# A change to a kernel

A Trainium2 kernel in raw Bass. Each change is traced through the code before it is run; then its result is given, and at the end why.

## The inputs

From the reference program:

~~~python
kernel_name = 'mk_seq_postln_d1_jaxref_r8_07f90b'
~~~

The reference program's inputs, by name, type and shape:

~~~text
L0_attn_x: float32 [16, 256, 128]
L0_attn_Wq: float32 [128, 128]
L0_attn_Wk: float32 [128, 128]
L0_attn_Wv: float32 [128, 128]
L0_attn_Wo: float32 [128, 128]
L0_attn_W_gamma: float32 [2, 64]
L0_attn_b_gamma: float32 [2, 64]
L0_attn_W_lambda: float32 [2, 64]
L0_attn_b_lambda: float32 [2, 64]
L0_ffn_w_gate: float32 [352, 128]
L0_ffn_w_up: float32 [352, 128]
L0_ffn_w_down: float32 [128, 352]
~~~

## The kernel

This version passes the check below. Parts that the changes do not touch are left out, as marked.

~~~python
from contextlib import ExitStack
import concourse.bass as bass
from concourse import mybir
ALU = mybir.AluOpType
ACT = mybir.ActivationFunctionType
AX = mybir.AxisListType
F32 = mybir.dt.float32
I32 = mybir.dt.int32
BF16 = mybir.dt.bfloat16
P = 128
BATCH, T, D = 16, 256, 128
H, DK = 2, 64
FF = 352
BLK = 16
TILES = BATCH * T // P
GT = 4
GW = GT * P
GROUPS = TILES // GT
SEQ = GW // T
PT = 2
PAIRS = TILES // PT
CH = [(0, P), (P, P), (2 * P, FF - 2 * P)]
FB = FF // BLK
DB = D // BLK
HW = PT * FF
NW = HW + PT * D
HB = HW // BLK
NB = NW // BLK
LN_EPS = 1e-5
NORM_MAX = 1e12
# ... lines 31 to 39 left out
MID = P // 2 - 1
MARKS = 2 * GT
# ... lines 42 to 45 left out
def postln_block(nc, xT_d, x_d, wqkv_d, wo_d, gates_d, wg_d, wu_d, wd_d, const_d, out_d):
    ctx = ExitStack()
    with ctx:
# ... lines 49 to 52 left out
        wqkv = sb("wqkv", [P, 3, P])
        wo = sb("wo", [P, P])
# ... lines 55 to 57 left out
        ident, head_ones, causal = consts[:, 0, :], consts[:, 1, :], consts[:, 2, :]
# ... lines 59 to 61 left out
        zero = sb("zero", [P, 1])
        half = sb("half", [P, GT])
        eps = sb("eps", [P, GT])
# ... lines 65 to 73 left out
        wdT = sb("wdT", [P, 3, P + 2])
        wd_sum = sb("wd_sum", [P, 3])
        xT = sb("xT", [P, GROUPS, GW])
        x = sb("x", [P, TILES, P])
        x1 = x
        q_sb = sb("q_sb", [P, 2, GW])
        v_sb = sb("v_sb", [P, 2, GW])
        k_sq = sb("k_sq", [P, GW])
        ss_log = sb("ss_log", [P, GW])
        k_rn = sb("k_rn", [P, GW])
        kn = sb("kn", [P, 2, GW])
        e_lam = sb("e_lam", [P, GW])
        e_gam = sb("e_gam", [P, GW])
        one_plus = sb("one_plus", [P, GW])
        inv_rho = sb("inv_rho", [P, GW])
        log_inv = sb("log_inv", [P, GW])
        rho = sb("rho", [P, GW])
        cum = sb("cum", [P, GW])
        cent = sb("cent", [P, GW])
        gap_tail = sb("gap_tail", [P, SEQ])
        gap = sb("gap", [P, SEQ])
        cum_max = sb("cum_max", [P, P])
        marks = sb("marks", [P, GROUPS * MARKS])
# ... lines 97 to 108 left out
        fall = sb("fall", [P, 2, GW])
        wr = sb("wr", [P, GW])
        u_sb = sb("u_sb", [P, 2, SEQ, 3, P])
        uT = sb("uT", [P, 2, SEQ, 3, P])
        a_sb = sb("a_sb", [P, 2, 2 * SEQ, 3, P])
        yT = sb("yT", [P, 2, GW])
        res = sb("res", [P, 2, GT, P])
        stats = sb("stats", [P, GT, 6])
        mv = sb("mv", [P, 2, GT, 2])
        var_eps = sb("var_eps", [P, 2, GT])
        rstd = sb("rstd", [P, 2, GT])
# ... lines 120 to 128 left out
        h_sum = sb("h_sum", [P, PT, FF])
# ... lines 130 to 134 left out
        silu = sb("silu", [P, 2, PT, FF])
        hqT = sb("hqT", [P, 2, PT, 3, P])
        res2 = sb("res2", [P, 2, PT, P + 2])
        squares = sb("squares", [P, PT, P])
        sum_sq = sb("sum_sq", [P, 2, PT])
        var_eps2 = sb("var_eps2", [P, PT])
        rstd2 = sb("rstd2", [P, 2, PT])
# ... lines 142 to 165 stand in the diff
            x_normed h_normed x_stepped h_stepped h_based x_summed h_summed x_rounded h_rounded x_quantised h_quantised h_turned h_copied down
            res2_done squared2 eps2_added rstd2_done shift2_done normed2
            stored_a stored_b
            marked spanned reached gate_reached judged counted far_known
            slow_x slow_proj slow_sq slow_ss slow_log slow_rn slow_kn slow_exp slow_plus slow_inv slow_rho
            slow_wr slow_zero slow_sel slow_rows slow_in slow_state slow_prod slow_sum slow_y slow_out
            slow_res slow_stat slow_agg slow_eps slow_pow slow_shift slow_x1""".split()
        S = {n: sem(n) for n in names}
        first_run = {}
        def after(eng, name, count):
            if isinstance(count, int) and count <= 0:
                return
            eng.wait_ge(S[name], count + first_run.get(name, 0))
        def cols(buf, p):
            return buf[:, p, :]
# ... lines 181 to 186 left out
        def over_tile_blocks(scales):
            n = scales.shape[-1] // PT
            return tiles(scales).unsqueeze(3).to_broadcast([P, PT, n, BLK])
        def over_blocks(scales):
            n = scales.shape[-1]
            return scales.unsqueeze(2).to_broadcast([P, n, BLK])
        def all_steps(eng, step, step2):
            for j in range(4):
                step(j, j % 2, j // 2)
# ... lines 196 to 206 stand in the diff
        def ffn_steps(eng, step, first=0):
            for j in range(first, 8):
                step(j, j % 2, j // 2)
            with eng.Fori(4, PAIRS // 2) as i:
                step(2 * i, 0, i)
                step(2 * i + 1, 1, i)
            for j in range(PAIRS, PAIRS + 6):
                step(j, j % 2, j // 2)
        def live2(j, lag):
            return not isinstance(j, int) or lag <= j < PAIRS + lag
        def batch(j):
            return (0 if live2(j, 2) else HW), (NW if live2(j, 0) else HW)
        def second_run(eng, step):
# ... lines 220 to 239 left out
        def _(sp):
# ... lines 241 to 251 left out
            sp.dma_start(xT[:, 2:GROUPS, :].rearrange("p g t -> p (g t)"), xT_d[:, 2 * GW:]).then_inc(S["loaded_xr"], 16)
            sp.dma_start(wo[:, :], wo_d).then_inc(S["loaded_wo"], 16)
            sp.dma_start(x[:, :, :], x_d.rearrange("(t p) d -> p t d", p=P)).then_inc(S["loaded_xtok"], 16)
            def step(j, p, i):
                if not live2(j, 6):
                    return
                g = j - 6
                after(sp, "normed2", g + 1)
                dst = out_d[bass.ts(g, PT * P), :].rearrange("(t p) d -> p t d", p=P)
                sp.dma_start(dst, y_out[:, p]).then_inc(S[("stored_a", "stored_b")[p]], 16)
            ffn_steps(sp, step)
            sp.wait_ge(S["stored_a"], 8 * PAIRS)
            sp.wait_ge(S["stored_b"], 8 * PAIRS)
            with if_too_far(sp):
                sp.dma_start(x[:, :, :], x_d.rearrange("(t p) d -> p t d", p=P)).then_inc(S["slow_x"], 16)
                second_run(sp, step)
                sp.wait_ge(S["stored_a"], 16 * PAIRS)
                sp.wait_ge(S["stored_b"], 16 * PAIRS)
        @block.tensor
        def _(pe):
            pe.wait_ge(S["loaded_w"], 32)
            pe.wait_ge(S["loaded_c"], 16)
# ... lines 274 to 341 stand in the diff
                    pe.wait_ge(S["q_copied"], GROUPS)
                    for part in range(2):
                        for c, (_, rows) in enumerate(CH):
# ... lines 345 to 369 stand in the diff
                    after(pe, "x_quantised", g + 1)
                    after(pe, "x_copied", g)
                    after(pe, "h_copied", 2 * (g - 4) + 1)
                    for t in range(PT):
                        mm = pe.transpose(ps_xt[:, t * P:(t + 1) * P], b_q[:, q, HW + t * P:HW + (t + 1) * P], ident)
                    mm.then_inc(S["x_turned"], 1)
                def turn_h(t):
                    for c, (at, rows) in enumerate(CH):
                        mm = pe.transpose(ps_ht[0:rows, t, c * P:(c + 1) * P],
                                          b_q[:, p, t * FF + at:t * FF + at + rows], ident)
                    mm.then_inc(S["h_turned"], 1)
                def up(t):
                    return pe.matmul(ps_up[o][:, t, :], xqT[:, o, t, :], wuT[:, :], start=True, stop=True)
                if isinstance(j, int) and j == 1:
                    turn_x(0, 0)
                if live2(j, 1):
# ... lines 386 to 388 left out
                    for t in range(PT):
                        mm = pe.matmul(ps_g[:, t, :], xqT[:, o, t, :], wgT[:, :], start=True, stop=True)
                    mm.then_inc(S["gate_up"], 1)
# ... lines 392 to 410 left out
                if live2(j, 4):
                    g = j - 4
                    after(pe, "h_copied", 2 * (g + 1))
                    for t in range(PT):
# ... lines 415 to 417 left out
                        mm = pe.matmul(ps_dn[:, t, 0:P], ident,
# ... lines 419 to 422 left out
            with if_too_far(pe):
                pe.wait_ge(S["slow_x"], 16)
                with pe.Fori(0, GROUPS) as g:
# ... lines 426 to 429 left out
                    pe.matmul(ps[:, 2, :], wqkv[:, 2, :], rhs, start=True, stop=True).then_inc(S["slow_proj"], 1)
                    pe.wait_ge(S["slow_sq"], g + 1)
                    pe.matmul(ps[:, 3, :], head_ones, k_sq[:, :], start=True, stop=True).then_inc(S["slow_ss"], 1)
                    with pe.Fori(0, DK) as n:
                        pe.wait_ge(S["slow_sel"], g * DK + n + 1)
                        pe.wait_ge(S["slow_prod"], g * DK + n + 1)
                        pe.matmul(ps[:, 4, :], row_sel[:, :], v_sb[:, 0, :], start=True, stop=True)
                        pe.matmul(ps[:, 5, :], row_sel[:, :], q_sb[:, 0, :], start=True, stop=True).then_inc(S["slow_rows"], 1)
                    pe.wait_ge(S["slow_y"], g + 1)
                    for t in range(GT):
                        mm = pe.matmul(ps[:, 6, t * P:(t + 1) * P], yT[:, 0, t * P:(t + 1) * P], wo[:, :],
                                       start=True, stop=True, skip_group_check=True)
                    mm.then_inc(S["slow_out"], 1)
                pe.wait_ge(S["slow_x1"], GROUPS + 1)
                second_run(pe, step2)
        @block.scalar
        def _(act):
# ... lines 447 to 460 stand in the diff
                                         bias=gates[:, 1:2]).then_inc(S["lam_exp"], 1)
                    after(act, "inv_done", g)
                    nc.scalar.activation(e_gam[:, :], cols(kn, o), ACT.Exp, scale=neg_gates[:, 2:3],
# ... lines 464 to 524 stand in the diff
                    after(act, "x_turned", g + 1)
                    after(act, "gate_up", 2 * (g - 1))
                    nc.scalar.copy(xqT[:, q].rearrange("p t k -> p (t k)"), ps_xt).then_inc(S["x_copied"], 1)
                if isinstance(j, int) and j == 1:
                    copy_x(0, 0)
                if live2(j, 5):
# ... lines 531 to 533 left out
                    nc.scalar.copy(res2[:, o], ps_dn).then_inc(S["res2_done"], 1)
                if live2(j, 0):
                    after(act, "x_normed", j + 1)
                    after(act, "x_rounded", j)
                    nc.scalar.activation(x_step[:, :], x_norm[:, :], ACT.Square, scale=STEP_GAIN).then_inc(S["x_stepped"], 1)
# ... lines 539 to 543 left out
                if live2(j, 2):
# ... lines 545 to 550 left out
                    nc.scalar.activation(h_magic[:, :, :], h_step[:, :, :], ACT.Identity,
                                         bias=step_base[:, 0:1]).then_inc(S["h_based"], 1)
# ... lines 553 to 564 left out
                if live2(j, 5):
                    g = j - 5
                    after(act, "res2_done", g + 1)
                    for t in range(PT):
                        sq = nc.scalar.activation(squares[:, t, :], res2[:, o, t, 0:P], ACT.Square, scale=ROOT_P,
                                                  bias=res2[:, o, t, P + 1:P + 2], accum_out=sum_sq[:, o, t:t + 1])
                    sq.then_inc(S["squared2"], 1)
                if live2(j, 6):
# ... lines 573 to 575 left out
                    for t in range(PT):
                        last = nc.scalar.activation(y_out[:, p, t, :], res2[:, p, t, 0:P], ACT.Identity,
                                                    scale=rstd2[:, p, t:t + 1], bias=shift2[:, p, t:t + 1])
                    last.then_inc(S["normed2"], 1)
            all_steps(act, step, step2)
            with if_too_far(act):
                nc.scalar.preload_act_table_set("natural_log_exp_and_others")
                with act.Fori(0, GROUPS) as g:
# ... lines 584 to 591 left out
                    nc.scalar.activation(k_rn[:, :], ss_log[:, :], ACT.Exp, scale=-0.5,
                                         bias=norm_bias[:, 0:1]).then_inc(S["slow_rn"], 1)
                    act.wait_ge(S["slow_kn"], g + 1)
                    nc.scalar.activation(e_lam[:, :], kn[:, 0, :], ACT.Exp, scale=gates[:, 0:1], bias=gates[:, 1:2])
                    nc.scalar.activation(e_gam[:, :], kn[:, 0, :], ACT.Exp, scale=neg_gates[:, 2:3],
                                         bias=neg_gates[:, 3:4]).then_inc(S["slow_exp"], 1)
# ... lines 598 to 600 left out
        def _(dve):
# ... lines 602 to 633 left out
            def judge_reach():
                dve.wait_ge(S["marked"], GROUPS)
# ... lines 636 to 639 left out
                v.tensor_tensor(s3[:, :, 1], m3[:, :, 1], m3[:, :, 0], ALU.subtract).then_inc(S["spanned"], 1)
                v.tensor_reduce(reach[:, 1:2], m3[:, :, 1], AX.X, ALU.max).then_inc(S["reached"], 1)
                dve.wait_ge(S["spanned"], 1)
                v.tensor_reduce(reach[:, 0:1], spans[:, :], AX.X, ALU.max).then_inc(S["reached"], 1)
                s4 = spans[:, :].rearrange("p (s h) -> p s h", h=4)
                v.tensor_tensor(m4[:, :, 0], s4[:, :, 1], s4[:, :, 2], ALU.add).then_inc(S["spanned"], 1)
                dve.wait_ge(S["spanned"], 2)
                v.tensor_reduce(reach[:, 2:3], m4[:, :, 0], AX.X, ALU.max).then_inc(S["reached"], 1)
                v.tensor_tensor(abs_gates[:, :], gates[:, :], neg_gates[:, :], ALU.max).then_inc(S["gate_reached"], 1)
                dve.wait_ge(S["gate_reached"], 1)
                v.tensor_tensor(gate_reach[:, 0:1], abs_gates[:, 0:1], gates[:, 1:2], ALU.add)
                v.tensor_tensor(gate_reach[:, 1:2], abs_gates[:, 2:3], gates[:, 3:4], ALU.subtract).then_inc(S["gate_reached"], 1)
                dve.wait_ge(S["gate_reached"], 2)
                v.tensor_reduce(reach[:, 3:4], gate_reach[:, :], AX.X, ALU.max).then_inc(S["reached"], 1)
                dve.wait_ge(S["reached"], 4)
                v.tensor_tensor(reach[:, :], reach[:, :], reach_gain[:, :], ALU.mult).then_inc(S["reached"], 1)
                dve.wait_ge(S["reached"], 5)
# ... lines 657 to 682 stand in the diff
                    after(dve, "fall_done", g + 1)
# ... lines 684 to 715 stand in the diff
                        dve.wait_ge(S["loaded_xtok"], 16)
                    after(dve, "o_proj", g + 1)
# ... lines 718 to 760 stand in the diff
                        v.tensor_scalar(wdT[:, 0:2, at], wd_sum[:, 0:2], gain, None, ALU.mult)
                        mean = v.tensor_scalar(wdT[0:CH[2][1], 2, at:at + 1], wd_sum[0:CH[2][1], 2:3], gain, None,
                                               ALU.mult)
                    mean.then_inc(S["w_mean"], 1)
            def step2(j, p, i):
                o = p ^ 1
                if isinstance(j, int) and j < 6 and j % 2 == 0:
                    dve.wait_ge(S["x1_done"], j // 2 + 1)
                if isinstance(j, int) and j == 5:
                    dve.wait_ge(S["x1_done"], GROUPS)
                if live2(j, 2):
# ... lines 772 to 774 left out
                    v.tensor_tensor(ps_up[p], silu[:, p], ps_up[p], ALU.mult).then_inc(S["hidden"], 1)
# ... lines 776 to 832 left out
            with if_too_far(dve):
                v.memset(one_plus[:, :], 0.0).then_inc(S["slow_prod"], 1)
                with dve.Fori(0, GROUPS) as g:
# ... lines 836 to 850 left out
                    with dve.Fori(0, DK) as n:
# ... lines 852 to 854 left out
                        for s in range(SEQ):
                            seq = slice(s * T, (s + 1) * T)
# ... lines 857 to 862 left out
                        v.tensor_tensor(y_sum[:, :], y_sum[:, :], cent[:, :], ALU.add).then_inc(S["slow_sum"], 1)
                    dve.wait_ge(S["slow_sum"], (g + 1) * (DK + 1))
                    v.tensor_scalar(yT[:, 0, :], y_sum[:, :], -1.0, None, ALU.mult).then_inc(S["slow_y"], 1)
                    dve.wait_ge(S["slow_out"], g + 1)
                    v.tensor_tensor(res[:, 0].rearrange("p t d -> p (t d)"),
                                    x[:, bass.ts(g, GT), :].rearrange("p t d -> p (t d)"), ps[:, 6, :],
                                    ALU.add).then_inc(S["slow_res"], 1)
                    dve.wait_ge(S["slow_res"], g + 1)
                    for t in range(GT):
                        st = v.bn_stats(stats[:, t, :], res[:, 0, t, :])
                    st.then_inc(S["slow_stat"], 1)
                    dve.wait_ge(S["slow_stat"], g + 1)
                    v.memset(far[:, :], 0.0)
                    for t in range(GT):
                        st = v.bn_aggr(mv[:, 0, t, :], stats[:, t, :])
                    st.then_inc(S["slow_agg"], 1)
                    dve.wait_ge(S["slow_x1"], g + 2)
                dve.wait_ge(S["slow_x1"], GROUPS + 1)
                second_run(dve, step2)
        @block.gpsimd
        def _(pool):
            gp = nc.gpsimd
# ... lines 885 to 910 stand in the diff
                if isinstance(j, int) and j == 1:
                    pool.wait_ge(S["w_cc"], 1)
                    gp.tensor_tensor(wt_flat, wc_flat, w_flat, ALU.add).then_inc(S["w_sum"], 1)
                if isinstance(j, int) and j == 2:
                    pool.wait_ge(S["w_sum"], 1)
                    gp.tensor_tensor(w_flat, wt_flat, wc_flat, ALU.subtract).then_inc(S["w_rnd"], 1)
                if isinstance(j, int) and j == 3:
                    pool.wait_ge(S["w_rnd"], 1)
                    pool.wait_ge(S["w_sc"], 1)
                    gp.tensor_tensor(blocks(wq_flat), blocks(w_flat), over_blocks(w_scale[:, :]), ALU.mult).then_inc(S["w_qd"], 1)
            def step2(j, p, i):
                o = p ^ 1
                if live2(j, 3):
                    g = j - 3
                    after(pool, "h_summed", g + 1)
                    after(pool, "h_quantised", g)
                    gp.tensor_tensor(h_round[:, :], h_magic[:, :, :].rearrange("p t f -> p (t f)"),
                                     h_sum[:, :, :].rearrange("p t f -> p (t f)"), ALU.subtract).then_inc(S["h_rounded"], 1)
                    after(pool, "h_rounded", g + 1)
                    after(pool, "h_turned", 2 * (g - 1))
                    gp.tensor_tensor(blocks(b_q[:, o, 0:HW]), blocks(h_round[:, :]),
                                     over_blocks(block_scale[:, o, 0:HB]), ALU.mult).then_inc(S["h_quantised"], 1)
                if live2(j, 0):
                    after(pool, "x_rounded", j + 1)
                    after(pool, "x_turned", j - 1)
                    gp.tensor_tensor(blocks(b_q[:, p, HW:NW]), blocks(x_round[:, p]),
                                     over_blocks(block_scale[:, p, HB:NB]), ALU.mult).then_inc(S["x_quantised"], 1)
                if live2(j, 6):
                    g = j - 6
                    after(pool, "squared2", g + 1)
                    after(pool, "normed2", g - 1)
                    gp.tensor_tensor(var_eps2[:, :], sum_sq[:, p, :], eps[:, 0:PT], ALU.add).then_inc(S["eps2_added"], 1)
                    after(pool, "eps2_added", g + 1)
                    gp.tensor_tensor(rstd2[:, p, :], var_eps2[:, :], half[:, 0:PT], ALU.pow).then_inc(S["rstd2_done"], 1)
                    after(pool, "rstd2_done", g + 1)
                    gp.tensor_tensor(shift2[:, p, :], res2[:, p, :, P], rstd2[:, p, :],
                                     ALU.mult).then_inc(S["shift2_done"], 1)
# ... lines 948 to 1003 left out
~~~

## The check

Each version is built for the chip and then run in the instruction-level simulator with its race detector on. The run must end, and the outputs must be finite and agree with the reference within bounds. A version can fail by a data race, a semaphore race, a deadlock, NaN or inf, wrong values, a read of memory that it has not written, or a refusal by the build. The simulator fills memory that was never written with NaN and refuses most reads of bytes that still belong to an earlier tile.

## Change 1, to the kernel above

~~~diff
--- before.py
+++ after.py
@@ -142,24 +142,24 @@
         shift2 = sb("shift2", [P, 2, PT])
         y_out = sb("y_out", [P, 2, PT, P])
         ps = ctx.enter_context(nc.psum_tensor("ps", [P, 8, 512], F32))
-        ps_k, ps_q, ps_v = ps[:, 0, :], ps[:, 1, :], ps[:, 2, :]
+        ps_k, ps_q, ps_v = ps[:, 0, :], ps[:, 1, :], ps[:, 7, :]
         ps_ss = ps_q
-        ps_u = [ps[:, 3, 0:3 * P], ps[:, 4, 0:3 * P]]
-        ps_y = ps[:, 3, :]
-        ps_o = ps[:, 4, :]
-        ps_a = [ps[:, b, 0:3 * P] for b in (5, 6, 7, 2)]
+        ps_u = [ps[:, 2, 0:3 * P], ps[:, 3, 0:3 * P]]
+        ps_y = ps[:, 2, :]
+        ps_o = ps[:, 3, :]
+        ps_a = ps[:, 4:8, 0:3 * P]
         ps_g = ps[:, 0:2, 0:FF]
-        ps_up = [ps[:, 2:4, 0:FF], ps[:, 4:6, 0:FF]]
-        ps_max = [ps[:, b, FF:FF + NB] for b in (2, 4)]
-        ps_inv = [ps[:, b, FF + NB:FF + 2 * NB] for b in (2, 4)]
+        ps_up = [ps[:, 4:6, 0:FF], ps[:, 2:4, 0:FF]]
+        ps_max = [ps[:, b, FF:FF + NB] for b in (4, 2)]
+        ps_inv = [ps[:, b, FF + NB:FF + 2 * NB] for b in (4, 2)]
         ps_ht = ps[:, 6:8, 0:3 * P]
         ps_xt = ps[:, 6, 0:PT * P]
         ps_dn = ps[:, 7, 0:PT * (P + 2)].rearrange("p (t n) -> p t n", t=PT)
         names = """loaded_w loaded_wo loaded_c loaded_x0 loaded_x1 loaded_xr loaded_xtok loaded_ffn pads setup
-            k_proj q_proj v_proj k_summed scored u_turned y_summed o_proj
+            k_proj q_proj v_proj k_summed scored0 scored1 u_turned y_summed o_proj
             q_copied k_squared ss_logged k_rnormed lam_exp gam_exp inv_logged rho_done fall_done grow_done
-            anchored crossed u_copied
-            k_normed plus_one inv_done cum_done centred tailed gapped written u_grown u_moved v_copied masked y_done
+            anchored crossed0 crossed1 u_copied
+            k_normed plus_one inv_done cum_done centred tailed gapped written u_grown u_moved v_copied masked0 masked1 y_done
             res_done stat_done agg_done eps_added rstd_done shifted x1_done
             w_amax w_sc w_pd w_iv w_nrm w_ex w_cc w_sum w_rnd w_qd w_turned w_copied wd_summed w_mean
             x_turned x_copied gate_up siluted hidden amaxed scaled padded inverted
@@ -196,11 +196,12 @@
             with eng.Fori(2, GROUPS // 2) as i:
                 step(2 * i, 0, i)
                 step(2 * i + 1, 1, i)
-            step2(0, 0, 0)
             step(GROUPS, 0, GROUPS // 2)
             step(GROUPS + 1, 1, GROUPS // 2)
+            step(GROUPS + 2, 0, GROUPS // 2 + 1)
+            step2(0, 0, 0)
             step2(1, 1, 0)
-            step(GROUPS + 2, 0, GROUPS // 2 + 1)
+            step(GROUPS + 3, 1, GROUPS // 2 + 1)
             ffn_steps(eng, step2, 2)
         def live(j, lag):
             return not isinstance(j, int) or lag <= j < GROUPS + lag
@@ -274,68 +275,79 @@
             def scores(g, p, s):
                 after(pe, "v_copied", g + 1)
                 after(pe, "q_copied", g + 1)
+                after(pe, ("crossed0", "crossed1")[s], g)
                 for hd in range(H):
                     n, rows = H * s + hd, slice(DK * hd, DK * hd + DK)
-                    after(pe, "crossed", 4 * (g - 1) + n + 1)
-                    pe.matmul(ps_a[n][:, 0:2 * P], v_sb[rows, p, s * T:s * T + P],
+                    pe.matmul(ps_a[:, n, 0:2 * P], v_sb[rows, p, s * T:s * T + P],
                               q_sb[rows, p, s * T:(s + 1) * T], start=True, stop=True)
                 for hd in range(H):
                     n, rows = H * s + hd, slice(DK * hd, DK * hd + DK)
-                    pe.matmul(ps_a[n][:, 2 * P:3 * P], v_sb[rows, p, s * T + P:(s + 1) * T],
-                              q_sb[rows, p, s * T + P:(s + 1) * T], start=True, stop=True).then_inc(S["scored"], 1)
+                    mm = pe.matmul(ps_a[:, n, 2 * P:3 * P], v_sb[rows, p, s * T + P:(s + 1) * T],
+                                   q_sb[rows, p, s * T + P:(s + 1) * T], start=True, stop=True)
+                mm.then_inc(S[("scored0", "scored1")[s]], 1)
             def step(j, p, i):
                 o = p ^ 1
-                if live(j, 0):
-                    g = j
-                    if isinstance(j, int) and j < 3:
-                        pe.wait_ge(S[("loaded_x0", "loaded_x1", "loaded_xr")[j]], 16)
+                if live(j, 3):
+                    g = j - 3
+                    after(pe, "u_moved", g + 1)
+                    for s in range(SEQ):
+                        after(pe, ("y_done", "res_done")[s], g)
+                        for b in range(3):
+                            mm = pe.transpose(ps_u[s][:, b * P:(b + 1) * P], u_sb[:, o, s, b, :], ident)
+                        mm.then_inc(S["u_turned"], 1)
+                if live(j, 1):
+                    g = j - 1
                     rhs = xT[:, bass.ds(g, 1), :].rearrange("p g t -> p (g t)")
-                    after(pe, "k_normed", g)
-                    pe.matmul(ps_k, wqkv[:, 1, :], rhs, start=True, stop=True).then_inc(S["k_proj"], 1)
+                    after(pe, "ss_logged", g + 1)
+                    pe.matmul(ps_q, wqkv[:, 0, :], rhs, start=True, stop=True).then_inc(S["q_proj"], 1)
                 if live(j, 2):
                     g = j - 2
+                    scores(g, p, 0)
+                if live(j, 3):
+                    g = j - 3
                     after(pe, "u_copied", 2 * (g + 1))
-                    after(pe, "crossed", 4 * (g + 1))
+                    after(pe, "crossed0", g + 1)
+                    after(pe, "crossed1", g + 1)
                     for s in range(SEQ):
                         for hd in range(H):
                             rows = slice(DK * hd, DK * hd + DK)
                             n = H * s + hd
-                            pe.matmul(ps_y[rows, s * T:s * T + P], uT[:, p, s, 0, rows], a_sb[:, p, n, 0, :],
+                            pe.matmul(ps_y[rows, s * T:s * T + P], uT[:, o, s, 0, rows], a_sb[:, o, n, 0, :],
                                       start=True, stop=True, skip_group_check=True)
-                            pe.matmul(ps_y[rows, s * T + P:(s + 1) * T], uT[:, p, s, 1, rows], a_sb[:, p, n, 1, :],
+                            pe.matmul(ps_y[rows, s * T + P:(s + 1) * T], uT[:, o, s, 1, rows], a_sb[:, o, n, 1, :],
                                       start=True, stop=False, skip_group_check=True)
-                            mm = pe.matmul(ps_y[rows, s * T + P:(s + 1) * T], uT[:, p, s, 2, rows],
-                                           a_sb[:, p, n, 2, :], start=False, stop=True, skip_group_check=True)
+                            mm = pe.matmul(ps_y[rows, s * T + P:(s + 1) * T], uT[:, o, s, 2, rows],
+                                           a_sb[:, o, n, 2, :], start=False, stop=True, skip_group_check=True)
                     mm.then_inc(S["y_summed"], 1)
+                if live(j, 0):
+                    g = j
+                    if isinstance(j, int) and j < 3:
+                        pe.wait_ge(S[("loaded_x0", "loaded_x1", "loaded_xr")[g]], 16)
+                    rhs = xT[:, bass.ds(g, 1), :].rearrange("p g t -> p (g t)")
+                    after(pe, "k_normed", g)
+                    pe.matmul(ps_k, wqkv[:, 1, :], rhs, start=True, stop=True).then_inc(S["k_proj"], 1)
+                if live(j, 3):
+                    g = j - 3
+                    if isinstance(j, int) and j == 3:
+                        pe.wait_ge(S["loaded_wo"], 16)
+                    after(pe, "y_done", g + 1)
+                    for t in range(GT):
+                        mm = pe.matmul(ps_o[:, t * P:(t + 1) * P], yT[:, o, t * P:(t + 1) * P], wo[:, :],
+                                       start=True, stop=True, skip_group_check=True)
+                    mm.then_inc(S["o_proj"], 1)
                 if live(j, 1):
-                    scores(j - 1, o, 0)
+                    g = j - 1
+                    rhs = xT[:, bass.ds(g, 1), :].rearrange("p g t -> p (g t)")
+                    after(pe, "crossed1", g)
+                    pe.matmul(ps_v, wqkv[:, 2, :], rhs, start=True, stop=True).then_inc(S["v_proj"], 1)
                 if live(j, 0):
                     g = j
                     after(pe, "k_squared", g + 1)
                     after(pe, "q_copied", g)
                     pe.matmul(ps_ss, head_ones, k_sq[:, :], start=True, stop=True).then_inc(S["k_summed"], 1)
-                if live(j, 2):
-                    g = j - 2
-                    if isinstance(j, int) and j == 2:
-                        pe.wait_ge(S["loaded_wo"], 16)
-                    after(pe, "y_done", g + 1)
-                    for t in range(GT):
-                        mm = pe.matmul(ps_o[:, t * P:(t + 1) * P], yT[:, p, t * P:(t + 1) * P], wo[:, :],
-                                       start=True, stop=True, skip_group_check=True)
-                    mm.then_inc(S["o_proj"], 1)
                 if live(j, 1):
-                    scores(j - 1, o, 1)
-                if live(j, 0):
-                    g = j
-                    after(pe, "ss_logged", g + 1)
-                    pe.matmul(ps_q, wqkv[:, 0, :], rhs, start=True, stop=True).then_inc(S["q_proj"], 1)
-                if live(j, 1):
-                    after(pe, "u_moved", j)
-                    for s in range(SEQ):
-                        after(pe, ("y_done", "res_done")[s], j - 1)
-                        for b in range(3):
-                            mm = pe.transpose(ps_u[s][:, b * P:(b + 1) * P], u_sb[:, o, s, b, :], ident)
-                        mm.then_inc(S["u_turned"], 1)
+                    g = j - 1
+                    scores(g, o, 1)
                 if isinstance(j, int) and j == GROUPS:
                     pe.wait_ge(S["w_qd"], 1)
                     pe.wait_ge(S["k_normed"], GROUPS)
@@ -345,25 +357,22 @@
                             mm = pe.transpose(ps[:, part, c * P:c * P + rows], w_q[0:rows, 3 * part + c, :],
                                               ident[0:rows, 0:rows])
                     mm.then_inc(S["w_turned"], 1)
-                if live(j, 0):
-                    g = j
-                    after(pe, "crossed", 4 * g)
-                    pe.matmul(ps_v, wqkv[:, 2, :], rhs, start=True, stop=True).then_inc(S["v_proj"], 1)
-                if isinstance(j, int) and j == GROUPS:
-                    pe.wait_ge(S["crossed"], 4 * (GROUPS - 1) + 1)
+                if isinstance(j, int) and j == GROUPS + 1:
+                    pe.wait_ge(S["crossed1"], GROUPS)
                     wq_cols = w_q[:, :, :].rearrange("p c k -> p (c k)")
                     for c, (at, rows) in enumerate(CH):
-                        mm = pe.transpose(ps[0:rows, 5, c * P:(c + 1) * P],
+                        mm = pe.transpose(ps[0:rows, 7, c * P:(c + 1) * P],
                                           wq_cols[:, 6 * P + at:6 * P + at + rows], ident)
                     mm.then_inc(S["w_turned"], 1)
             def step2(j, p, i):
                 o = p ^ 1
                 if isinstance(j, int) and j == 1 and not first_run:
-                    pe.wait_ge(S["crossed"], 4 * GROUPS)
-                    pe.wait_ge(S["y_done"], GROUPS)
+                    pe.wait_ge(S["crossed0"], GROUPS)
+                    pe.wait_ge(S["crossed1"], GROUPS)
                     pe.wait_ge(S["w_copied"], 2)
                 if isinstance(j, int) and j == 2 and not first_run:
                     pe.wait_ge(S["res_done"], GROUPS)
+                    pe.wait_ge(S["y_done"], GROUPS)
                     pe.wait_ge(S["w_copied"], 3)
                     pe.wait_ge(S["w_mean"], 1)
                 def turn_x(g, q):
@@ -447,14 +456,35 @@
             nc.scalar.preload_act_table_set("natural_log_exp_and_others")
             act.wait_ge(S["loaded_w"], 32)
             act.wait_ge(S["setup"], 1)
-            def cross(g, p, units):
-                for n in units:
-                    after(act, "masked", 4 * g + n + 1)
-                    nc.scalar.copy(a_sb[:, p, n, 1, :], ps_a[n][:, P:2 * P]).then_inc(S["crossed"], 1)
+            def cross(g, p, s):
+                after(act, ("masked0", "masked1")[s], g + 1)
+                after(act, "y_summed", g - 1)
+                nc.scalar.copy(a_sb[:, p, H * s:H * s + H, 1, :],
+                               ps_a[:, H * s:H * s + H, P:2 * P]).then_inc(S[("crossed0", "crossed1")[s]], 1)
             def step(j, p, i):
                 o = p ^ 1
+                if live(j, 3):
+                    g = j - 3
+                    after(act, "y_done", g - 1)
+                    nc.scalar.activation(cols(fall, o), cent[:, :], ACT.Exp, scale=-1.0,
+                                         bias=zero[:, 0:1]).then_inc(S["fall_done"], 1)
+                    after(act, "y_summed", g - 1)
+                    for s in range(SEQ):
+                        after(act, "u_turned", 2 * g + s + 1)
+                        nc.scalar.copy(uT[:, o, s].rearrange("p b t -> p (b t)"), ps_u[s]).then_inc(S["u_copied"], 1)
+                if live(j, 2):
+                    g = j - 2
+                    after(act, "inv_logged", g + 1)
+                    after(act, "written", g)
+                    nc.scalar.activation(rho[:, :], log_inv[:, :], ACT.Exp, scale=-1.0,
+                                         bias=zero[:, 0:1]).then_inc(S["rho_done"], 1)
+                    cross(g, p, 1)
                 if live(j, 1):
                     g = j - 1
+                    after(act, "q_proj", g + 1)
+                    after(act, "scored0", g - 1)
+                    after(act, "scored1", g - 1)
+                    nc.scalar.copy(cols(q_sb, o), ps_q).then_inc(S["q_copied"], 1)
                     after(act, "k_normed", g + 1)
                     after(act, "plus_one", g)
                     nc.scalar.activation(e_lam[:, :], cols(kn, o), ACT.Exp, scale=gates[:, 0:1],
@@ -464,61 +494,44 @@
                                          bias=neg_gates[:, 3:4]).then_inc(S["gam_exp"], 1)
                 if live(j, 2):
                     g = j - 2
-                    after(act, "y_done", g - 1)
-                    nc.scalar.activation(cols(fall, p), cent[:, :], ACT.Exp, scale=-1.0,
-                                         bias=zero[:, 0:1]).then_inc(S["fall_done"], 1)
-                if live(j, 1):
-                    g = j - 1
-                    after(act, "q_proj", g + 1)
-                    after(act, "scored", 4 * (g - 1))
-                    nc.scalar.copy(cols(q_sb, o), ps_q).then_inc(S["q_copied"], 1)
-                if live(j, 1):
-                    g = j - 1
-                    after(act, "inv_done", g + 1)
-                    after(act, "cum_done", g)
-                    nc.scalar.activation(log_inv[:, :], inv_rho[:, :], ACT.Ln, bias=zero[:, 0:1]).then_inc(S["inv_logged"], 1)
-                if live(j, 0):
-                    after(act, "k_proj", j + 1)
-                    after(act, "k_summed", j)
-                    nc.scalar.activation(k_sq[:, :], ps_k, ACT.Square).then_inc(S["k_squared"], 1)
-                if live(j, 1):
-                    g = j - 1
-                    after(act, "inv_logged", g + 1)
-                    after(act, "written", g)
-                    nc.scalar.activation(rho[:, :], log_inv[:, :], ACT.Exp, scale=-1.0,
-                                         bias=zero[:, 0:1]).then_inc(S["rho_done"], 1)
                     after(act, "centred", g + 1)
                     after(act, "u_grown", g)
                     nc.scalar.activation(grow[:, :], cent[:, :], ACT.Exp, bias=zero[:, 0:1]).then_inc(S["grow_done"], 1)
                     after(act, "gapped", g + 1)
                     after(act, "u_moved", g)
                     nc.scalar.activation(anchor[:, :], gap[:, :], ACT.Exp, bias=zero[:, 0:1]).then_inc(S["anchored"], 1)
-                    after(act, "y_summed", g - 1)
-                    cross(g, o, (0, 1))
+                if live(j, 0):
+                    g = j
+                    after(act, "k_proj", g + 1)
+                    after(act, "k_summed", g)
+                    nc.scalar.activation(k_sq[:, :], ps_k, ACT.Square).then_inc(S["k_squared"], 1)
+                if live(j, 1):
+                    g = j - 1
+                    after(act, "inv_done", g + 1)
+                    after(act, "cum_done", g)
+                    nc.scalar.activation(log_inv[:, :], inv_rho[:, :], ACT.Ln, bias=zero[:, 0:1]).then_inc(S["inv_logged"], 1)
                 if live(j, 0):
                     g = j
                     after(act, "k_summed", g + 1)
                     nc.scalar.activation(ss_log[:, :], ps_ss, ACT.Ln, scale=LOG_GAIN,
                                          bias=log_floor[:, 0:1]).then_inc(S["ss_logged"], 1)
+                if live(j, 2):
+                    g = j - 2
+                    cross(g, p, 0)
+                if live(j, 0):
+                    g = j
                     after(act, "ss_logged", g + 1)
                     after(act, "k_normed", g)
                     nc.scalar.activation(k_rn[:, :], ss_log[:, :], ACT.Exp, scale=-0.5,
                                          bias=norm_bias[:, 0:1]).then_inc(S["k_rnormed"], 1)
-                if live(j, 1):
-                    cross(j - 1, o, (2, 3))
-                if live(j, 1):
-                    g = j - 1
-                    after(act, "y_summed", g - 1)
-                    for s in range(SEQ):
-                        after(act, "u_turned", 2 * g + s + 1)
-                        nc.scalar.copy(uT[:, o, s].rearrange("p b t -> p (b t)"), ps_u[s]).then_inc(S["u_copied"], 1)
                 if isinstance(j, int) and j == GROUPS:
                     act.wait_ge(S["w_turned"], 1)
                     nc.scalar.copy(wgT[:, :], ps[:, 0, 0:FF]).then_inc(S["w_copied"], 1)
                     nc.scalar.copy(wuT[:, :], ps[:, 1, 0:FF]).then_inc(S["w_copied"], 1)
+                if isinstance(j, int) and j == GROUPS + 1:
                     act.wait_ge(S["w_turned"], 2)
-                    nc.scalar.copy(wdT[:, 0:2, 0:P], ps[:, 5, 0:2 * P].rearrange("p (c n) -> p c n", c=2))
-                    nc.scalar.copy(wdT[0:CH[2][1], 2, 0:P], ps[0:CH[2][1], 5, 2 * P:3 * P]).then_inc(S["w_copied"], 1)
+                    nc.scalar.copy(wdT[:, 0:2, 0:P], ps[:, 7, 0:2 * P].rearrange("p (c n) -> p c n", c=2))
+                    nc.scalar.copy(wdT[0:CH[2][1], 2, 0:P], ps[0:CH[2][1], 7, 2 * P:3 * P]).then_inc(S["w_copied"], 1)
             def step2(j, p, i):
                 o = p ^ 1
                 def copy_x(g, q):
@@ -657,26 +670,73 @@
                 v.tensor_reduce(far[:, :], reach[:, :], AX.X, ALU.max).then_inc(S["reached"], 1)
                 dve.wait_ge(S["reached"], 6)
                 v.tensor_scalar(far[:, :], far[:, :], SPAN_MAX, None, ALU.is_gt).then_inc(S["judged"], 1)
-            def mask(g, p, units):
-                for n in units:
-                    after(dve, "scored", 4 * g + n + 1)
-                    pair = ps_a[n].rearrange("p (b t) -> p b t", b=3)[:, 0:3:2, :]
-                    v.tensor_tensor(a_sb[:, p, n, 0:3:2, :], pair, causal.unsqueeze(1).to_broadcast([P, 2, P]),
-                                    ALU.mult).then_inc(S["masked"], 1)
+            def mask(g, p, s):
+                after(dve, ("scored0", "scored1")[s], g + 1)
+                after(dve, "y_summed", g - 1)
+                pair = ps_a[:, H * s:H * s + H, :].rearrange("p n (b t) -> p n b t", b=3)[:, :, 0:3:2, :]
+                v.tensor_tensor(a_sb[:, p, H * s:H * s + H, 0:3:2, :], pair,
+                                causal.unsqueeze(1).unsqueeze(1).to_broadcast([P, H, 2, P]),
+                                ALU.mult).then_inc(S[("masked0", "masked1")[s]], 1)
             def step(j, p, i):
                 o = p ^ 1
+                if live(j, 3):
+                    g = j - 3
+                    after(dve, "res_done", g + 1)
+                    for t in range(GT):
+                        st = v.bn_stats(stats[:, t, :], res[:, o, t, :])
+                    st.then_inc(S["stat_done"], 1)
+                    after(dve, "stat_done", g + 1)
                 if live(j, 1):
                     g = j - 1
-                    after(dve, "lam_exp", g + 1)
-                    v.tensor_scalar(one_plus[:, :], e_lam[:, :], 1.0, None, ALU.add).then_inc(S["plus_one"], 1)
-                    after(dve, "plus_one", g + 1)
-                    after(dve, "gam_exp", g + 1)
-                    after(dve, "inv_logged", g)
-                    v.scalar_tensor_tensor(out=inv_rho[:, :], in0=e_gam[:, :], scalar=1.0, in1=one_plus[:, :],
-                                           op0=ALU.add, op1=ALU.mult).then_inc(S["inv_done"], 1)
-                    after(dve, "v_proj", g + 1)
-                    after(dve, "scored", 4 * (g - 1))
-                    v.tensor_copy(cols(v_sb, o), ps_v).then_inc(S["v_copied"], 1)
+                    after(dve, "marked", g)
+                    after(dve, "inv_logged", g + 1)
+                    for t in range(GT):
+                        tile = slice(t * P, (t + 1) * P)
+                        last = v.tensor_tensor_scan(cum[:, tile], log_inv[:, tile], cum_max[:, :], 0.0, ALU.add, ALU.min)
+                    last.then_inc(S["cum_done"], 1)
+                if live(j, 3):
+                    g = j - 3
+                    for t in range(GT):
+                        st = v.bn_aggr(mv[:, o, t, :], stats[:, t, :])
+                    st.then_inc(S["agg_done"], 1)
+                if live(j, 1):
+                    g = j - 1
+                    mask(g, o, 1)
+                if live(j, 0):
+                    g = j
+                    after(dve, "k_rnormed", g + 1)
+                    after(dve, "gam_exp", g - 1)
+                    after(dve, "lam_exp", g - 1)
+                    v.scalar_tensor_tensor(out=cols(kn, p), in0=k_rn[:, :], scalar=NORM_MAX, in1=ps_k,
+                                           op0=ALU.min, op1=ALU.mult).then_inc(S["k_normed"], 1)
+                if live(j, 1):
+                    g = j - 1
+                    after(dve, "cum_done", g + 1)
+                    after(dve, "fall_done", g)
+                    c3 = cum[:, :].rearrange("p (t k) -> p t k", k=P)
+                    x3 = cent[:, :].rearrange("p (t k) -> p t k", k=P)
+                    v.tensor_tensor(x3, c3, c3[:, :, MID:MID + 1].to_broadcast([P, GT, P]),
+                                    ALU.subtract).then_inc(S["centred"], 1)
+                if live(j, 4):
+                    g = j - 4
+                    after(dve, "rstd_done", g + 1)
+                    for t in range(GT):
+                        st = v.tensor_scalar(x1[:, bass.ds(GT * g + t, 1), :].rearrange("p t d -> p (t d)"), res[:, p, t, :],
+                                             mv[:, p, t, 0:1], rstd[:, p, t:t + 1], ALU.subtract, ALU.mult)
+                    st.then_inc(S["x1_done"], 1)
+                if live(j, 1):
+                    g = j - 1
+                    after(dve, "cum_done", g + 1)
+                    c3 = cum[:, :].rearrange("p (t k) -> p t k", k=P)
+                    v.tensor_tensor(gap_tail[:, :], c3[:, 0:GT:2, MID], c3[:, 0:GT:2, P - 1], ALU.subtract).then_inc(S["tailed"], 1)
+                    after(dve, "rho_done", g + 1)
+                    after(dve, "u_grown", g)
+                    v.scalar_tensor_tensor(out=wr[:, :], in0=rho[:, :], scalar=-1.0, in1=cols(kn, o),
+                                           op0=ALU.add, op1=ALU.mult).then_inc(S["written"], 1)
+                    after(dve, "tailed", g + 1)
+                    after(dve, "anchored", g)
+                    c3 = cum[:, :].rearrange("p (t k) -> p t k", k=P)
+                    v.tensor_tensor(gap[:, :], gap_tail[:, :], c3[:, 1:GT:2, MID], ALU.subtract).then_inc(S["gapped"], 1)
                 if live(j, 2):
                     g = j - 2
                     after(dve, "y_summed", g + 1)
@@ -684,32 +744,24 @@
                     after(dve, "o_proj", g - 1)
                     v.scalar_tensor_tensor(out=cols(yT, p), in0=ps_y, scalar=-1.0, in1=cols(fall, p),
                                            op0=ALU.mult, op1=ALU.mult).then_inc(S["y_done"], 1)
+                if live(j, 0):
+                    g = j
+                    after(dve, "lam_exp", g + 1)
+                    v.tensor_scalar(one_plus[:, :], e_lam[:, :], 1.0, None, ALU.add).then_inc(S["plus_one"], 1)
                 if live(j, 1):
                     g = j - 1
-                    after(dve, "inv_logged", g + 1)
-                    for t in range(GT):
-                        tile = slice(t * P, (t + 1) * P)
-                        last = v.tensor_tensor_scan(cum[:, tile], log_inv[:, tile], cum_max[:, :], 0.0,
-                                                    ALU.add, ALU.min)
-                    last.then_inc(S["cum_done"], 1)
                     after(dve, "cum_done", g + 1)
-                    c3 = cum[:, :].rearrange("p (t k) -> p t k", k=P)
-                    x3 = cent[:, :].rearrange("p (t k) -> p t k", k=P)
-                    after(dve, "fall_done", g)
-                    v.tensor_tensor(x3, c3, c3[:, :, MID:MID + 1].to_broadcast([P, GT, P]),
-                                    ALU.subtract).then_inc(S["centred"], 1)
-                    after(dve, "anchored", g)
-                    v.tensor_tensor(gap_tail[:, :], c3[:, 0:GT:2, MID], c3[:, 0:GT:2, P - 1],
-                                    ALU.subtract).then_inc(S["tailed"], 1)
-                    after(dve, "tailed", g + 1)
-                    v.tensor_tensor(gap[:, :], gap_tail[:, :], c3[:, 1:GT:2, MID], ALU.subtract).then_inc(S["gapped"], 1)
-                    after(dve, "rho_done", g + 1)
-                    after(dve, "u_grown", g)
-                    v.scalar_tensor_tensor(out=wr[:, :], in0=rho[:, :], scalar=-1.0, in1=cols(kn, o),
-                                           op0=ALU.add, op1=ALU.mult).then_inc(S["written"], 1)
+                    v.tensor_copy(marks[:, bass.ts(g, MARKS)], cum[:, MID:GW:P // 2]).then_inc(S["marked"], 1)
+                if live(j, 0):
+                    g = j
+                    after(dve, "plus_one", g + 1)
+                    after(dve, "gam_exp", g + 1)
+                    after(dve, "inv_logged", g)
+                    v.scalar_tensor_tensor(out=inv_rho[:, :], in0=e_gam[:, :], scalar=1.0, in1=one_plus[:, :],
+                                           op0=ALU.add, op1=ALU.mult).then_inc(S["inv_done"], 1)
                 if live(j, 1):
-                    after(dve, "y_summed", j - 2)
-                    mask(j - 1, o, (0, 1))
+                    g = j - 1
+                    mask(g, o, 0)
                 if live(j, 2):
                     g = j - 2
                     if isinstance(j, int) and j == 2:
@@ -718,43 +770,20 @@
                     v.tensor_tensor(res[:, p].rearrange("p t d -> p (t d)"),
                                     x[:, bass.ts(g, GT), :].rearrange("p t d -> p (t d)"), ps_o,
                                     ALU.add).then_inc(S["res_done"], 1)
-                if live(j, 1):
-                    mask(j - 1, o, (2, 3))
                 if live(j, 0):
                     g = j
-                    after(dve, "k_rnormed", g + 1)
-                    after(dve, "gam_exp", g - 1)
-                    after(dve, "lam_exp", g - 1)
-                    v.scalar_tensor_tensor(out=cols(kn, p), in0=k_rn[:, :], scalar=NORM_MAX, in1=ps_k,
-                                           op0=ALU.min, op1=ALU.mult).then_inc(S["k_normed"], 1)
-                if live(j, 2):
-                    g = j - 2
-                    after(dve, "res_done", g + 1)
-                    for t in range(GT):
-                        st = v.bn_stats(stats[:, t, :], res[:, p, t, :])
-                    st.then_inc(S["stat_done"], 1)
-                    after(dve, "stat_done", g + 1)
-                if live(j, 1):
-                    v.tensor_copy(marks[:, bass.ts(j - 1, MARKS)], cum[:, MID:GW:P // 2]).then_inc(S["marked"], 1)
-                if live(j, 2):
-                    for t in range(GT):
-                        st = v.bn_aggr(mv[:, p, t, :], stats[:, t, :])
-                    st.then_inc(S["agg_done"], 1)
-                if live(j, 3):
-                    g = j - 3
-                    after(dve, "rstd_done", g + 1)
-                    for t in range(GT):
-                        st = v.tensor_scalar(x1[:, bass.ds(GT * g + t, 1), :].rearrange("p t d -> p (t d)"), res[:, o, t, :],
-                                             mv[:, o, t, 0:1], rstd[:, o, t:t + 1], ALU.subtract, ALU.mult)
-                    st.then_inc(S["x1_done"], 1)
+                    after(dve, "v_proj", g + 1)
+                    after(dve, "scored0", g - 1)
+                    after(dve, "scored1", g - 1)
+                    v.tensor_copy(cols(v_sb, p), ps_v).then_inc(S["v_copied"], 1)
                 if isinstance(j, int) and j == 0:
                     weight_scales()
                 if isinstance(j, int) and j == 1:
                     weight_magic()
-                if isinstance(j, int) and j == GROUPS + 1:
-                    dve.wait_ge(S["w_turned"], 2)
-                    v.tensor_reduce(wd_sum[:, 0:2], ps[:, 5, 0:2 * P].rearrange("p (c n) -> p c n", c=2), AX.X, ALU.add)
-                    v.tensor_reduce(wd_sum[0:CH[2][1], 2:3], ps[0:CH[2][1], 5, 2 * P:3 * P], AX.X,
+                if isinstance(j, int) and j == GROUPS + 2:
+                    dve.wait_ge(S["w_copied"], 3)
+                    v.tensor_reduce(wd_sum[:, 0:2], ps[:, 7, 0:2 * P].rearrange("p (c n) -> p c n", c=2), AX.X, ALU.add)
+                    v.tensor_reduce(wd_sum[0:CH[2][1], 2:3], ps[0:CH[2][1], 7, 2 * P:3 * P], AX.X,
                                     ALU.add).then_inc(S["wd_summed"], 1)
                     dve.wait_ge(S["wd_summed"], 1)
                     for at, gain in ((P, -1.0 / P), (P + 1, -ROOT_P / P)):
@@ -885,26 +914,26 @@
             pool.wait_ge(S["setup"], 1)
             def step(j, p, i):
                 o = p ^ 1
-                if live(j, 1):
-                    g = j - 1
+                if live(j, 2):
+                    g = j - 2
                     after(pool, "grow_done", g + 1)
                     after(pool, "written", g + 1)
                     after(pool, "u_turned", 2 * (g - 1))
                     for s in range(SEQ):
                         seq = slice(s * T, (s + 1) * T)
-                        last = gp.tensor_tensor(u_sb[:, o, s, 0:3:2, :], wr[:, seq].rearrange("p (b t) -> p b t", b=2),
+                        last = gp.tensor_tensor(u_sb[:, p, s, 0:3:2, :], wr[:, seq].rearrange("p (b t) -> p b t", b=2),
                                                 grow[:, seq].rearrange("p (b t) -> p b t", b=2), ALU.mult)
                     last.then_inc(S["u_grown"], 1)
                     after(pool, "u_grown", g + 1)
                     after(pool, "anchored", g + 1)
-                    gp.tensor_tensor(u_sb[:, o, :, 1, :], u_sb[:, o, :, 0, :],
+                    gp.tensor_tensor(u_sb[:, p, :, 1, :], u_sb[:, p, :, 0, :],
                                      anchor[:, :].unsqueeze(2).to_broadcast([P, SEQ, P]), ALU.mult).then_inc(S["u_moved"], 1)
-                if live(j, 2):
-                    g = j - 2
+                if live(j, 3):
+                    g = j - 3
                     after(pool, "agg_done", g + 1)
-                    gp.tensor_tensor(var_eps[:, p, :], mv[:, p, :, 1], eps[:, :], ALU.add).then_inc(S["eps_added"], 1)
+                    gp.tensor_tensor(var_eps[:, o, :], mv[:, o, :, 1], eps[:, :], ALU.add).then_inc(S["eps_added"], 1)
                     after(pool, "eps_added", g + 1)
-                    gp.tensor_tensor(rstd[:, p, :], var_eps[:, p, :], half[:, :], ALU.pow).then_inc(S["rstd_done"], 1)
+                    gp.tensor_tensor(rstd[:, o, :], var_eps[:, o, :], half[:, :], ALU.pow).then_inc(S["rstd_done"], 1)
                 if isinstance(j, int) and j == 0:
                     pool.wait_ge(S["w_iv"], 1)
                     gp.tensor_tensor(blocks(w_flat), blocks(w_flat), over_blocks(w_inv[:, :]), ALU.mult).then_inc(S["w_nrm"], 1)
~~~

### Trace

1. Hunks in order.
- PSUM map: `ps_v` goes to bank 7, `ps_u` to 2 and 3, `ps_y` to 2, `ps_o` to 3. `ps_a` becomes one view of banks 4 to 7, and `ps_up`, `ps_max`, `ps_inv` swap to (4, 2).
- Names: `scored`, `crossed`, `masked` each become a pair 0/1.
- `all_steps`: `step2(0)` comes after step 10, and `step(GROUPS + 3)` is added after `step2(1)`.
- PE: reordered. u transposes, y and o_proj lag 3; q and v projections and scores s=1 lag 1; scores s=0 lags 2. The down-weight transposes use bank 7 at j=9.
- ACT: fall, u_copied lag 3; rho, grow, anchor, cross lag 2; `wdT` copies at j=9.
- DVE: `mask` handles two units at once; stats lag 3, x1 lags 4, y_done and res lag 2, v_copied lags 0; `wd_sum` at j=10.
- Pool: u lags 2, rstd lags 3.

2. Trip counts. TILES=32, GROUPS=8, PAIRS=16. Integer steps are 0..3, the Fori with i=2,3 gives j=4..7, then 8, 9, 10, 11. The deepest lag is 4 (x1), so g=j-4 is 0 at j=4 and 7 at j=11. PE's lag 3 ends at j=10. In the Fori the smallest symbolic counts are zero or more, such as `after(act, "y_summed", g - 1)` with g=1 at j=4. All eight groups are covered.

3. Start-up: can DVE step 0 finish? It does k_normed(0), then `after(dve, "lam_exp", g + 1)` needs ACT step 1. That runs after q_copied(0), which needs q_proj(0) of PE step 1, which needs `ss_logged` 1 from ACT step 0. v_copied(0) needs v_proj(0) in PE step 1. In front of that stands k_proj(1), which needs k_normed 1, already done. `weight_scales` follows, so Pool's `w_iv` wait has a way forward as far as printed. The loads are waited at j=0,1,2 before k_proj, and q and v use the same xT group one step later on the same engine.

4. DVE step 1: mask(0,1) needs scored1=1 from the end of PE step 1, which wants v_copied 1 and q_copied 1. written(0) needs rho_done 1 at ACT step 2, whose preceding work is none. mask(0,0) needs scored0=1 at PE step 2, behind q_proj(1), which needs ss_logged 2 from ACT step 1. ACT step 1 needs inv_done 1 from DVE step 0. v_copied(1) needs v_proj(1), gated by `crossed1` 1: ACT step 2's cross(0,1) after masked1=1. No cycle.

5. Middle trip, j=5. DVE centred(4) wants fall_done 4, which is fall(3) at the head of ACT step 6. ACT must finish step 5: grow(3) needs centred 4 from DVE step 4, Ln(4) needs inv_done 5 from DVE step 4, cross(3,0) needs masked0=4 from DVE step 4, and k_rn(5) needs k_normed 5. All earlier. written(4) wants rho_done 5 at ACT step 6, behind u_copied(3). That needs PE step 6 transposes, with u_moved 4 from Pool step 5, y_done 3 and res_done 3 from DVE step 4. Pool step 5 needs grow(3), written(3), anchored(3). All available.

6. Still j=5: y_done(3) needs y_summed 4 in PE step 6. Before it are q_proj(5), needing ss_logged 6 (ACT step 5), and scores(4,·,0), needing v_copied 5, q_copied 5 and crossed0=4. y itself needs u_copied 8 and crossed1=4 (ACT step 5). res_done(3) then needs o_proj(3), behind k_proj(6), which needs k_normed 6 issued earlier in DVE step 5. inv_done(5) needs gam_exp 6 in ACT step 6, behind cross(4,·,1), whose masked1=5 was issued earlier in DVE step 5. v_copied(5) needs v_proj(5), crossed1=5. It closes.

7. Bank 7 is shared by `ps_v` and unit 3. v_proj(g) waits crossed1 ≥ g, and cross waited masked1, so both readers of scores(g-1,1) are finished. scores(g,·,1) waits v_copied g+1. Units 0 and 1 are rewritten only after crossed0 ≥ g. ACT and DVE never read the same pair of banks together because cross follows mask. The scores in each bank also take only one row tile, since hd fixes both.

8. Banks 2 and 3: transposes wait y_done g and res_done g; y waits u_copied 2(g+1); o_proj follows y_done g+1. Bank 1: q_proj waits ss_logged g+1, k_summed waits q_copied g. Bank 0: k_proj waits k_normed g, and the Square read is covered by the k_squared wait before k_summed. These satisfy the Trainium skill's PSUM rule to guard by bank and quadrant rather than by address.

9. Slot parity. a_sb: mask(j-1) writes o, cross(j-2) writes p, and y(j-3) reads o; each equals the parity of its group. Both writers wait y_summed g-1, so group g-2 is consumed. u_sb: Pool writes p for j-2, PE reads o for j-3. fall: ACT o for j-3, DVE p for j-2. yT, res, mv, rstd and v_sb agree likewise.

10. Could single buffers be overwritten? cent is rewritten after fall_done g, and grow(g-1) precedes fall(g-1) on strict-FIFO ACT. `gap_tail` lost the anchored wait before `tailed`; but fall_done g, waited at centred, follows ACT's `gapped` g wait, so the old reader has completed. gap keeps `after(dve, "anchored", g)`. cum is protected by `marked` g, issued after gapped(g-1) on DVE. log_inv, wr, grow and anchor have cum_done, u_grown and u_moved waits, and before Ln(g+1) ACT waits `inv_done` g+2, which DVE gives after its own `rho_done` g+1 wait, so rho(g) has read log_inv.

11. Operands: the mask view is [128, 2, 2, 128], three free dimensions for output, PSUM input and broadcast, with H=2 matching the two units. Only one PSUM input is used. The ACT copy is [128, 2, 128] on both sides. `over_tile_blocks` elsewhere already has three free dimensions, though its call sites are left out; the Trainium skill gives three 3-D patterns for this instruction form, each later dimension stepping within a partition.

12. Tail. PE step 8 waits k_normed 8 and q_copied 8, then writes banks 0 and 1; q_copied(7) precedes the w_turned wait in ACT step 8. PE step 9 waits crossed1 ≥ 8, from cross(7,·,1) early in ACT step 9, before ACT waits w_turned 2. DVE step 10 waits w_copied 3, so ACT and DVE do not meet in bank 7. step2(2) on PE waits w_mean.

13. FFN banks: `up` for pair 0 writes banks 4 and 5 after crossed0 ≥ 8; turn_x uses bank 6 after crossed1 ≥ 8. Pair 1 uses banks 2 and 3 after res_done 8 and y_done 8. `ps_max[0]` at columns 352..439 overlaps units of `ps_a`, but DVE passed w_copied 3, issued after ACT's cross(7,·,0). x1(7) at step 11 needs rstd_done 8 from Pool step 10, and step2 first demands eight groups at j=5. No cycle through step2(0) or step2(1) shows in printed lines.

14. Left-out lines in the slow path and step2 could name `ps_v` or the old semaphores; this cannot be settled from the printed lines. The printed slow PE code uses explicit banks. `judge_reach` needs marked=8, reached at step 8.

15. Weighing: no fault was found. The riskiest access is v_proj into bank 7 over unit 3's scores, closed by `after(pe, "crossed1", g)` together with the masked1 wait inside `cross`. The forecast is a pass, with the residue on unseen lines.

Verdict before the run: it passes the check (chance of passing: 84 in 100).

### Result

The version passed the check. It also gave the right result on a Trainium2 chip.

## Why change 1 passed

A near version deadlocked:

~~~text
DeadlockException: Deadlock detected!
simulate(): machine quiescent with 9 timeline(s) still parked — deadlock:
  Core 0: ACT waits for DVE, DVE waits for ACT.
  The program has branches, so an instruction said to be still to come may never run.
  Core 0: ACT is stuck at I-1505 (Activation, kernel.py:551): x_normed (Sem177) is 0 and must be >= 1. DVE I-2710 (TensorTensor, kernel.py:849) would add 1, but comes 33 instructions after I-2619, where DVE is stuck; 19 more instructions would add to it.
[cut]
~~~

From that version to this one:

~~~diff
--- before.py
+++ after.py
@@ -197,8 +197,8 @@
                 step(2 * i, 0, i)
                 step(2 * i + 1, 1, i)
-            step2(0, 0, 0)
             step(GROUPS, 0, GROUPS // 2)
             step(GROUPS + 1, 1, GROUPS // 2)
             step(GROUPS + 2, 0, GROUPS // 2 + 1)
+            step2(0, 0, 0)
             step2(1, 1, 0)
             step(GROUPS + 3, 1, GROUPS // 2 + 1)
@@ -782,5 +782,5 @@
                     weight_magic()
                 if isinstance(j, int) and j == GROUPS + 2:
-                    dve.wait_ge(S["w_turned"], 2)
+                    dve.wait_ge(S["w_copied"], 3)
                     v.tensor_reduce(wd_sum[:, 0:2], ps[:, 7, 0:2 * P].rearrange("p (c n) -> p c n", c=2), AX.X, ALU.add)
                     v.tensor_reduce(wd_sum[0:CH[2][1], 2:3], ps[0:CH[2][1], 7, 2 * P:3 * P], AX.X,
~~~

The easiest place to break was the hand-over from `step` to `step2` at the tail, because ACT runs one step behind DVE. For group g, DVE's `written` and centring stand in step g+1. The `rho` activation stands in ACT step g+2, and fall(g-1), which centring awaits through `after(dve, "fall_done", g)`, also stands there.

The near version put `step2(0, 0, 0)` between steps 7 and 8. In DVE step 7, centring of group 6 needs fall_done 6, which fall(5) in ACT step 8 gives. ACT is already parked in step2(0): x_normed is 0 and must be 1. DVE adds it only in its own step2(0), 33 instructions past its stop. That is the printed ACT and DVE cycle. The message does not name DVE's wait, so `fall_done` is the likely one.

Moving the call after step 8 or 9 would not be enough (not run). DVE step 9's y_done(7) needs y_summed 8 from PE step 10, which needs u_copied 16 from ACT step 10. The line that holds is `step2(0, 0, 0)` after `step(GROUPS + 2, 0, GROUPS // 2 + 1)`. DVE step 10 then needs only `w_copied` 3 from ACT, given in ACT step 9. This rule comes from the code's order; the message confirms the blocked pair.

`dve.wait_ge(S["w_copied"], 3)` also keeps DVE's bank 7 read behind ACT's copies. The PSUM skill page counts two simultaneous reads as a collision.

The trace in hindsight. Steps 3 to 6 decided it: they follow the ACT and DVE lag round a first and a middle trip and find no cycle. The tail was only asserted: step 13 says "No cycle through step2(0) or step2(1) shows" without tracing that DVE step 9 depends on ACT step 10, which is why the call must stand after step 10. The near version stopped earlier on a dependence of the same kind, DVE step 7 on ACT step 8.

False, step 13: "`ps_max[0]` at columns 352..439". NB is 960 / 16 = 60, so the columns are 352..411; the overlap with the score banks is 352..383. The wait named there still covers it.

Step 14 rested on left-out lines. The passing run settles that the build meets no stale name or operand refusal there and that the branches which ran hold no cycle; whether the slow path ran is not shown. The correct chip result is given separately. Step 12 rightly closed the bank 7 reads through `w_copied`.

To carry over. When a change deepens the lags of a software pipeline across in-order engines, trace the tail: the next phase's first blocking wait on one engine must come after every step of that engine that the engine it waits for still needs, directly or through others, to reach the increment waited for.
